# A change to a kernel

A Trainium2 kernel in raw Bass. Each change is traced through the code before it is run; then its result is given, and at the end why.

## The reference

~~~python
import numpy as np
import jax
import jax.numpy as jnp
def _softmax(x, axis=-1):
    return jax.nn.softmax(x, axis=axis)
def _gelu(x):
    return jax.nn.gelu(x, approximate=True)
def _silu(x):
    return jax.nn.silu(x)
def _sigmoid(x):
    return jax.nn.sigmoid(x)
def _layernorm(x, axis=-1, eps=1e-05):
    m = jnp.mean(x, axis=axis, keepdims=True)
    v = jnp.var(x, axis=axis, keepdims=True)
    return (x - m) / jnp.sqrt(v + eps)
def _scatter_add(tgt, idx, src, axis=0):
    return tgt.at[idx].add(src)
def _segment_sum(src, seg, n):
    return jax.ops.segment_sum(src, seg, n)
kernel_name = 'mk_cond_resid_d2_seqx_r4_352840'
def setup_inputs(seed: int=0):
    np.random.seed(seed)
    _w = jnp.asarray
    def _rec_inputs():
        import jax
        import jax.numpy as jnp
        _rk = jax.random.key(seed)
        x = 8.748e-05 + 1 * jax.random.normal(jax.random.fold_in(_rk, 1), (4, 512, 512), jnp.float32)
        _lenS = 512 - jax.random.randint(jax.random.fold_in(_rk, 7), (4,), 0, max(1, 512 // 4) + 1, jnp.int32)
        _lenS2 = 512 - jax.random.randint(jax.random.fold_in(_rk, 8), (4,), 0, max(1, 512 // 4) + 1, jnp.int32)
        fside_BxSx1_0 = -0.00499425 + 1.0058 * jax.random.normal(jax.random.fold_in(_rk, 11), (4, 512, 1), jnp.float32)
        cond_2048 = 0.00513981 + 1.0024 * jax.random.normal(jax.random.fold_in(_rk, 12), (4, 512), jnp.float32)
        return (x, fside_BxSx1_0, cond_2048)
    x, fside_BxSx1_0, cond_2048 = _rec_inputs()
    def _L0_cond_setup():
        import jax, jax.numpy as jnp
        import numpy as np
        G, N, K = (16, 512, 5120)
        key = jax.random.key(seed)
        k1, k2, k3 = jax.random.split(key, 3)
        return {'emb_s': jax.random.normal(k1, (G, N, 1), dtype=jnp.float32), 'emb_t': jax.random.normal(k2, (G, 1, N), dtype=jnp.float32), 'attention_weights': jax.random.normal(k3, (G, N, N), dtype=jnp.float32), 'k': K}
    _L0_cond_all = _L0_cond_setup()
    _L0_cond_in = {k: v for k, v in _L0_cond_all.items() if k in ()}
    del _L0_cond_all
    def _L1_cond_setup():
        import jax, jax.numpy as jnp
        import numpy as np
        DIM = 512
        H = 16
        DH = 128
        INNER = H * DH
        MLP = 4 * DIM
        B, T = (2, 512)
        EPS = 1e-06
        def _ln(x):
            mu = jnp.mean(x, axis=-1, keepdims=True)
            var = jnp.var(x, axis=-1, keepdims=True)
            return (x - mu) * jax.lax.rsqrt(var + EPS)
        key = jax.random.key(seed)
        ks = jax.random.split(key, 12)
        s = 0.02
        return {'x': jax.random.normal(ks[0], (B, T, DIM), jnp.float32), 'timestep_embed': jax.random.normal(ks[1], (B, DIM), jnp.float32), 'ada_w': jax.random.normal(ks[2], (DIM, 6 * DIM), jnp.float32) * s, 'ada_b': jnp.zeros((6 * DIM,), jnp.float32), 'qkv_w': jax.random.normal(ks[3], (DIM, 3 * INNER), jnp.float32) * s, 'qkv_b': jnp.zeros((3 * INNER,), jnp.float32), 'out_w': jax.random.normal(ks[4], (INNER, DIM), jnp.float32) * s, 'out_b': jnp.zeros((DIM,), jnp.float32), 'ffn_w1': jax.random.normal(ks[5], (DIM, MLP), jnp.float32) * s, 'ffn_b1': jnp.zeros((MLP,), jnp.float32), 'ffn_w2': jax.random.normal(ks[6], (MLP, DIM), jnp.float32) * s, 'ffn_b2': jnp.zeros((DIM,), jnp.float32)}
    _L1_cond_all = _L1_cond_setup()
    _L1_cond_in = {k: v for k, v in _L1_cond_all.items() if k in ('ada_w', 'ada_b', 'qkv_w', 'qkv_b', 'out_w', 'out_b', 'ffn_w1', 'ffn_b1', 'ffn_w2', 'ffn_b2')}
    del _L1_cond_all
    return {'x': x, 'fside_BxSx1_0': fside_BxSx1_0, 'cond_2048': cond_2048, 'L1_cond_ada_w': _L1_cond_in['ada_w'], 'L1_cond_ada_b': _L1_cond_in['ada_b'], 'L1_cond_qkv_w': _L1_cond_in['qkv_w'], 'L1_cond_qkv_b': _L1_cond_in['qkv_b'], 'L1_cond_out_w': _L1_cond_in['out_w'], 'L1_cond_out_b': _L1_cond_in['out_b'], 'L1_cond_ffn_w1': _L1_cond_in['ffn_w1'], 'L1_cond_ffn_b1': _L1_cond_in['ffn_b1'], 'L1_cond_ffn_w2': _L1_cond_in['ffn_w2'], 'L1_cond_ffn_b2': _L1_cond_in['ffn_b2']}
def reference(x, fside_BxSx1_0, cond_2048, L1_cond_ada_w, L1_cond_ada_b, L1_cond_qkv_w, L1_cond_qkv_b, L1_cond_out_w, L1_cond_out_b, L1_cond_ffn_w1, L1_cond_ffn_b1, L1_cond_ffn_w2, L1_cond_ffn_b2):
    import jax
    import jax.numpy as jnp
    def _L0_cond_ref(emb_s, emb_t, attention_weights, k):
        import jax, jax.numpy as jnp
        import numpy as np
        G, N, K = (16, 512, 5120)
        g, n = (emb_s.shape[0], emb_s.shape[1])
        adj = emb_s * emb_t
        att = jax.nn.softmax(attention_weights, axis=-1) * (1.0 / np.sqrt(n).astype(np.float32))
        adj = adj * att
        diag = jnp.arange(n)
        adj = adj.at[:, diag, diag].set(-jnp.inf)
        flat = adj.reshape(g, n * n)
        _, idx = jax.lax.top_k(flat, k)
        rows = jnp.arange(g)[:, None]
        out = jnp.zeros((g, n * n), dtype=adj.dtype).at[rows, idx].set(1.0)
        return out.reshape(g, n, n)
    def _L1_cond_ref(x, timestep_embed, ada_w, ada_b, qkv_w, qkv_b, out_w, out_b, ffn_w1, ffn_b1, ffn_w2, ffn_b2):
        import jax, jax.numpy as jnp
        import numpy as np
        DIM = 512
        H = 16
        DH = 128
        INNER = H * DH
        MLP = 4 * DIM
        B, T = (2, 512)
        EPS = 1e-06
        def _ln(x):
            mu = jnp.mean(x, axis=-1, keepdims=True)
            var = jnp.var(x, axis=-1, keepdims=True)
            return (x - mu) * jax.lax.rsqrt(var + EPS)
        Bc, Tc, D = x.shape
        ada = (timestep_embed @ ada_w + ada_b)[:, None, :]
        shift1, scale1, gate1, shift2, scale2, gate2 = jnp.split(ada, 6, axis=-1)
        x1 = _ln(x) * (1.0 + scale1) + shift1
        qkv = (x1 @ qkv_w + qkv_b).reshape(Bc, Tc, 3, H, DH)
        q, k, v = (qkv[:, :, 0], qkv[:, :, 1], qkv[:, :, 2])
        scale = DH ** (-0.5)
        attn = jnp.einsum('bthd,bshd->bhts', q, k) * scale
        attn = jax.nn.softmax(attn, axis=-1)
        attn_out = jnp.einsum('bhts,bshd->bthd', attn, v).reshape(Bc, Tc, INNER)
        attn_out = attn_out @ out_w + out_b
        x = x + gate1 * attn_out
        x2 = _ln(x) * (1.0 + scale2) + shift2
        h = jax.nn.gelu(x2 @ ffn_w1 + ffn_b1, approximate=False)
        x = x + gate2 * (h @ ffn_w2 + ffn_b2)
        return x
    x = x + _L0_cond_ref(fside_BxSx1_0, cond_2048[:, None, :], x, 5120)
    x = x + _L1_cond_ref(x, cond_2048, L1_cond_ada_w, L1_cond_ada_b, L1_cond_qkv_w, L1_cond_qkv_b, L1_cond_out_w, L1_cond_out_b, L1_cond_ffn_w1, L1_cond_ffn_b1, L1_cond_ffn_w2, L1_cond_ffn_b2)
    return x
_drawn_inputs = setup_inputs
def setup_inputs(seed=0):
    import zlib
    import numpy as np
    out = dict(_drawn_inputs(seed))
    spreads = {'L1_cond_ada_b': (0.0, 0.363),
     'L1_cond_qkv_b': (0.0, 0.385),
     'L1_cond_out_b': (0.0, 0.359),
     'L1_cond_ffn_b1': (0.0, 0.672),
     'L1_cond_ffn_b2': (0.0, 0.361)}
    factors = {}
    for name, (base, spread) in spreads.items():
        noise = np.random.default_rng([zlib.crc32(name.encode()), seed]).standard_normal(out[name].shape)
        drawn = base * np.exp(spread * noise) if base else spread * noise
        out[name] = jnp.asarray(drawn.astype(out[name].dtype))
    for name, factor in factors.items():
        out[name] = (out[name] * factor).astype(out[name].dtype)
    return out
~~~

## The kernel

This version passes the check below. Parts that the changes do not touch are left out, as marked.

~~~python
from contextlib import ExitStack
import numpy as np
import concourse.bass as bass
from concourse import mybir
F32 = mybir.dt.float32
F32R = mybir.dt.float32r
I32 = mybir.dt.int32
U16 = mybir.dt.uint16
BF16 = mybir.dt.bfloat16
F16 = mybir.dt.float16
ALU = mybir.AluOpType
ACT = mybir.ActivationFunctionType
AX = mybir.AxisListType
P = 128
B, T, D = 4, 512, 512
H, DH = 16, 128
F = 2048
KTOP = 5120
EPS = 1e-6
SCALE = DH ** -0.5
C = D // P
NT = T // P
KC = F // P
HALF = 1024
QUAD = 4
NHALF = 48
NQKV = 24
NUNIT = 12
STEPS = 32
# ... lines 30 to 35 stand in the diff
for _name, _n in (("bq", H), ("bk", H), ("bv", H), ("ob", C), ("b1", KC), ("b2", C),
                  ("ada_b", 6 * C), ("s", B * NT), ("cond", C * B)):
    COLS[_name] = (_at, _at + _n)
# ... lines 39 to 52 stand in the diff
    for q in range(QUAD):
        for j in range(2):
            place[v_half(q, j)] = (0, j)
    for h in range(H):
        place[qk_half(h)] = (1, h % 2)
    for n in range(NQKV, NHALF):
        place[n] = ((n - NQKV) // 2 % 2, n % 2)
# ... lines 60 to 62 left out
def qk_half(h):
    if h < 2:
        return 2 + h
    if h < 14:
        return 4 + 6 * ((h - 2) // 4) + 2 + (h - 2) % 4
    return 22 + h - 14
PLACE = places()
def block_kernel(nc, x, cond, weights, ada_w, cols, out):
    ctx = ExitStack()
    with ctx:
        here = [(nc.sbuf_base + 31) // 32 * 32]
        def at(name, shape, dt, offset):
            return nc.alloc_sbuf_tensor_at(name, shape, dt, offset=offset)
        def room(nbytes):
            offset = here[0]
            here[0] += (nbytes + 31) // 32 * 32
            assert here[0] <= nc.sbuf_usable_end, here[0]
            return offset
        def new(name, shape, dt):
            n = 4 if dt in (F32, F32R, I32) else 2
            for s in shape[1:]:
# ... lines 84 to 105 stand in the diff
        eqm = at("eqm", [P, NT * T], BF16, pt_at + NT * T * 4)
        gtm = at("gtm", [P, NT * T], BF16, pt_at + NT * T * 6)
        v_at = room(2 * 2 * NT * T * 4)
        v = at("v", [P, 2, 2, NT, QUAD * DH], F32R, v_at)
        yT = at("yT", [P, C, T], F32, v_at)
        z = at("z", [P, NT, D], F32, v_at + 8192)
# ... lines 112 to 117 stand in the diff
        halves = new("halves", [P, P], F16)
        before = new("before", [P, P], F16)
        ada = new("ada", [P, 6 * C, B], F32)
        ada1 = new("ada1", [P, 2 * C], F32)
        ada2 = new("ada2", [P, 4 * C], F32)
        scur = new("scur", [P, NT], F32)
# ... lines 124 to 129 stand in the diff
        meanvar = new("meanvar", [P, NT, 2], F32)
        var = new("var", [P, NT], F32)
        std = new("std", [P, NT], F32)
        rstd = new("rstd", [P, NT], F32)
        newt = new("newt", [P, NT], F32)
        cand = new("cand", [P, 1], F32)
        ncand = new("ncand", [P, 1], F32)
        bit = new("bit", [P, 1], F32)
        nhbit = new("nhbit", [P, 1], F32)
        step_up = new("step_up", [P, 1], F32)
        found = new("found", [P, 1], F32)
        cnt_v = new("cnt_v", [P, 1], F16)
        cnt_s = new("cnt_s", [P, 1], F16)
        n_gt = new("n_gt", [P, 1], F16)
        n_eq = new("n_eq", [P, 1], F16)
        need = new("need", [P, 1], F32)
        rank0 = new("rank0", [P, 1], F32)
# ... lines 147 to 156 stand in the diff
        ada_done = sem("ada_done")
        q_done, k_done, v_done, pv_done = sem("q_done"), sem("k_done"), sem("v_done"), sem("pv_done")
        q_hi, k_hi, v_hi, o_hi = sem("q_hi"), sem("k_hi"), sem("v_hi"), sem("o_hi")
        q_lo, k_lo, v_lo, o_lo = sem("q_lo"), sem("k_lo"), sem("v_lo"), sem("o_lo")
        scores, nbias_ready, exp_done, prob_ready = (sem("scores"), sem("nbias_ready"),
                                                     sem("exp_done"), sem("prob_ready"))
        pt_done, pt_hi, pt_lo = sem("pt_done"), sem("pt_hi"), sem("pt_lo")
        y_done, y_gated, y_back = sem("y_done"), sem("y_gated"), sem("y_back")
        var_ready, std_ready, z_ready = sem("var_ready"), sem("std_ready"), sem("z_ready")
        zt_done, xt_hi, xt_lo = sem("zt_done"), sem("xt_hi"), sem("xt_lo")
        f_done, g_done, h_hi, h_lo = sem("f_done"), sem("g_done"), sem("h_hi"), sem("h_lo")
        y2_done, y2_gated, y2_back, out_ready = (sem("y2_done"), sem("y2_gated"), sem("y2_back"),
                                                 sem("out_ready"))
        xmax_ready, xexp_done, adj_ready, diag_done = (sem("xmax_ready"), sem("xexp_done"),
                                                       sem("adj_ready"), sem("diag_done"))
# ... lines 172 to 177 stand in the diff
        STORE_CREDIT = 16
        Y2_CREDIT = C
        block = ctx.enter_context(nc.Block())
        x_seq = x.rearrange("b (p i) d -> b p (i d)", p=P)
        out_seq = out.rearrange("b (p i) d -> b p (i d)", p=P)
        def seq(view, b):
            return view[b] if isinstance(b, int) else view[bass.ds(b, 1)].rearrange("a p n -> (a p) n")
        def wait_apart(eng, signal, value):
            eng.wait_ge(signal, value)
            eng.sem_inc(waits_met, 1)
        def w_wait(eng, b, n):
            eng.wait_ge(w_ready, b * NHALF + (n + 1 + W_CREDIT))
        @block.sync
        def _(sp):
            pairs = weights.rearrange("(m s) p n -> m s p n", s=2)
            def load_halves(b, lo, hi):
                with sp.Fori(lo // 2, hi // 2) as m:
                    for slot in range(2):
                        wait_apart(sp, w_ready, b * NHALF + m * 2 + (slot + W_CREDIT - 1))
# ... lines 197 to 205 stand in the diff
                    .then_inc(out_stored, 16)
            def sequence(b, first=False, last=False):
                load_halves(b, 0, 4)
                if not first:
                    store(b - 1)
                load_halves(b, 4, 8)
# ... lines 212 to 220 stand in the diff
            sequence(0, first=True)
            with sp.Fori(1, B - 1) as b:
# ... lines 223 to 225 left out
            sp.wait_ge(out_stored, 16 * B + STORE_CREDIT)
        @block.gpsimd
        def _(pool):
# ... lines 229 to 238 left out
            def clear_diagonal(t):
                wait_apart(pool, adj_ready, t + 1)
                nc.gpsimd.affine_select(out=adj[:, :, :], in_=adj[:, :, :], compare_op=ALU.not_equal,
                                        fill=minus_inf, base=0, pattern=[[-1, NT], [1, T]],
                                        channel_multiplier=-NT).then_inc(diag_done, 1)
            def split_lo(b, n):
                region, half = PLACE[n]
                span = slice(half * HALF, (half + 1) * HALF)
                pool.wait_ge(w_hi, b * NHALF + (n + 1))
                nc.gpsimd.tensor_tensor(w[:, region, 1, span], wraw[:, n % 2, :],
                                        w[:, region, 0, span].bitcast(F32), ALU.subtract)\
# ... lines 250 to 256 stand in the diff
            with pool.Fori(0, B - 1) as b:
                sequence(b)
            sequence(B - 1, last=True)
        @block.scalar
        def _(act_e):
# ... lines 262 to 279 stand in the diff
                                         bias=shift[:, c:c + 1], scale=scale1[:, c:c + 1]).then_inc(xt_hi, 1)
            def split_hi(b, n, freed, count):
                region, half = PLACE[n]
                act_e.wait_ge(freed, count)
                act_e.wait_ge(raw_in[n % 2], b * (16 * NHALF // 2) + 16 * (n // 2 + 1))
# ... lines 285 to 323 left out
            def head(b, h, last):
                for i in range(NT):
                    act_e.wait_ge(nbias_ready, b * (H * NT) + (h * NT + i + 1))
                    nc.scalar.activation(prob[:, i, :], bank[i][:, :], ACT.Exp, bias=nbias[:, i:i + 1],
                                         scale=SCALE, accum_out=rowsum[:, i:i + 1]).then_inc(exp_done, 1)
                if h + 1 < H:
                    qk_part(b, h + 1)
                if h + 2 < H:
                    split_qk(b, h + 2)
                elif h == 14:
                    split_unit(b, 1)
# ... lines 335 to 346 stand in the diff
                nc.scalar.activation(act[:, 0, h, :], bank[6][:, :], ACT.Identity, bias=col("bv", h))\
                    .then_inc(o_hi, 1)
            def sequence(b, last=False):
                split_qk(b, 0)
                split_qk(b, 1)
                for idx in range(QUAD):
                    v_part(b, idx)
                split_v(b, 1)
# ... lines 355 to 362 stand in the diff
                        topk_count(b + 1, step + 1)
                split_unit(b, 2)
                for u in range(1, 4):
# ... lines 366 to 372 stand in the diff
                    if f >= 4:
                        act_e.wait_ge(h_lo, b * KC + (f - 3))
                    nc.scalar.activation(tmp[:, f % 4, :], bank[4 + f % 4][:, :], ACT.Gelu,
                                         bias=col("b1", f)).then_inc(g_done, 1)
                    nc.scalar.activation(act[:, 0, f, :], bank[4 + f % 4][:, :], ACT.Gelu,
                                         bias=col("b1", f)).then_inc(h_hi, 1)
                    if f % 4 == 3:
                        split_unit(b, 4 + f // 4 + 2)
                for u in range(4):
                    for r in range(4):
# ... lines 383 to 398 stand in the diff
        @block.vector
        def _(dve):
            V = nc.vector
# ... lines 402 to 408 stand in the diff
                V.memset(bit[:, :], TOP_BIT)
                V.memset(nhbit[:, :], -TOP_BIT / 2)
                V.memset(ncand[:, :], 0.5 - TOP_BIT).then_inc(cand_ready, 1)
                dve.drain()
# ... lines 413 to 425 stand in the diff
                                    ALU.mult, ALU.mult)
            def topk_adj(t):
                dve.drain()
                dve.wait_ge(tb_in, t * 16 + 16)
                for i in range(NT):
# ... lines 431 to 447 stand in the diff
                dve.drain()
                if step % LEVEL != LEVEL - 1:
# ... lines 450 to 456 stand in the diff
                if step < LEVEL:
                    V.tensor_scalar(low[:, :], keys16[:, :, 1], found[:, :], float(1 << 17),
                                    ALU.subtract, ALU.mult)
                    dve.drain()
                    V.tensor_tensor(low[:, :], low[:, :], keys16[:, :, 0], ALU.add)
                    dve.drain()
                    start_level(t, step + 1)
                else:
                    with nc.allow_low_precision(reason=EXACT):
                        V.tensor_scalar(eqm[:, :], low[:, :], found[:, :], None, op0=ALU.is_equal, op1=ALU.add,
                                        accum_out=n_eq[:, :])
                        V.tensor_scalar(gtm[:, :], low[:, :], found[:, :], None, op0=ALU.is_gt, op1=ALU.add,
# ... lines 469 to 476 stand in the diff
                V.scalar_tensor_tensor(eqm[:, :], rank, need[:, :], eqm[:, :], ALU.is_le, ALU.mult)
# ... lines 478 to 485 stand in the diff
                for i in range(NT):
                    V.bn_stats(stats[:, i, part, :], src[:, i, lo:hi])
            def normalise(k, src, parts):
                dve.drain()
                for i in range(NT):
                    V.bn_aggr(meanvar[:, i, :], stats[:, i, 0:parts, :].rearrange("p a s -> p (a s)"))
                dve.drain()
                V.tensor_scalar(var[:, :], meanvar[:, :, 1], EPS, None, ALU.add).then_inc(var_ready, 1)
                dve.wait_ge(std_ready, k + 1)
                V.reciprocal(rstd[:, :], std[:, :])
                dve.drain()
                V.tensor_tensor(newt[:, :], rstd[:, :], rstd[:, :], ALU.mult)
                dve.drain()
                V.tensor_tensor(newt[:, :], newt[:, :], var[:, :], ALU.mult)
                dve.drain()
                V.tensor_scalar(newt[:, :], newt[:, :], -0.5, 1.5, ALU.mult, ALU.add)
                dve.drain()
                V.tensor_tensor(rstd[:, :], rstd[:, :], newt[:, :], ALU.mult)
                dve.drain()
                for i in range(NT):
                    V.tensor_scalar(z[:, i, :], src[:, i, :], meanvar[:, i, 0:1], rstd[:, i:i + 1],
                                    ALU.subtract, ALU.mult).then_inc(z_ready, 1)
# ... lines 508 to 515 left out
            def v_part(b, idx):
                dve.wait_ge(v_hi, b * H + (idx + 1))
                bk = bank[4 + idx] if idx < 4 else bank[7]
                V.tensor_tensor(v[:, (idx // 4) % 2, 1, idx % 4, :], bk[:, :],
                                v[:, (idx // 4) % 2, 0, idx % 4, :].bitcast(F32), ALU.subtract).then_inc(v_lo, 1)
            def biased_lo(dst, src, bias, hi):
                return V.scalar_tensor_tensor(dst, src, bias, hi.bitcast(F32), ALU.add, ALU.subtract)
            def qk_part(b, h):
                dve.wait_ge(q_hi, b * H + (h + 1))
# ... lines 525 to 530 stand in the diff
                    if i < NT:
                        dve.wait_ge(scores, b * (H * NT) + (tile + i + 1))
                        V.reduce_max(rowmax[:, i:i + 1], bank[i][:, :], AX.X)
                    if i:
                        dve.wait_ge(exp_done, b * (H * NT) + (tile + i))
                        V.reciprocal(rinv[:, i - 1:i], rowsum[:, i - 1:i])
                    dve.drain()
                    if i < NT:
                        V.tensor_scalar(nbias[:, i:i + 1], rowmax[:, i:i + 1], -SCALE, None, ALU.mult)\
                            .then_inc(nbias_ready, 1)
                    if i:
                        V.tensor_scalar(prob[:, i - 1, :], prob[:, i - 1, :], rinv[:, i - 1:i], None, ALU.mult)\
# ... lines 543 to 562 stand in the diff
                                ALU.add, ALU.mult).then_inc(gated, 1)
# ... lines 564 to 567 left out
            def sequence(b, last=False):
                src = ada[:, 2 * C:6 * C, b] if isinstance(b, int) else \
                    ada[:, 2 * C:6 * C, bass.ds(b, 1)].rearrange("p c a -> p (c a)")
                V.tensor_copy(ada2[:, :], src)
                for idx in range(QUAD):
# ... lines 573 to 583 stand in the diff
                def attn_gate(u):
                    gate(y_done, y_gated, b, u, "ob", ada2[:, 0:C])
                def mlp_gate(u):
                    gate(y2_done, y2_gated, b, u, "b2", ada2[:, 3 * C:4 * C])
                def add_back(back, base, u):
                    dve.wait_ge(back, b * C + (u + 1))
                    part = slice(u * P, (u + 1) * P)
                    return V.tensor_tensor(x2[:, :, part], base[:, :, part],
                                           bank[u][:, :].rearrange("p (i j) -> p i j", i=NT), ALU.add)
                attn_gate(0)
                for u in range(1, 4):
                    for r in range(4):
                        step_at(("out", u, r))
                        if u > 1 and r == 0:
# ... lines 598 to 606 stand in the diff
                normalise(b * 2 + 1, x2, 2)
                modulate(b * 2 + 1, ada2[:, C:2 * C], ada2[:, 2 * C:3 * C])
# ... lines 609 to 616 left out
                for u in range(4):
                    for r in range(4):
# ... lines 619 to 633 stand in the diff
            def next_modulation(t):
                src = ada[:, 0:2 * C, t] if isinstance(t, int) else \
                    ada[:, 0:2 * C, bass.ds(t, 1)].rearrange("p c a -> p (c a)")
                V.tensor_copy(ada1[:, :], src)
            dve.wait_ge(small_in, 16)
# ... lines 639 to 646 stand in the diff
            ada_b = small[:, COLS["ada_b"][0]:COLS["ada_b"][1]]
            V.tensor_tensor(ada[:, :, :], bank[0][:, 0:6 * C * B].rearrange("p (m b) -> p m b", b=B),
                            ada_b.unsqueeze(2).to_broadcast([P, 6 * C, B]), ALU.add)
            dve.drain()
# ... lines 651 to 653 left out
            dve.drain()
# ... lines 655 to 664 left out
        def _(pe):
# ... lines 666 to 668 left out
                return pe.matmul(dst, w_lo_ap, x_hi_ap, start=False, stop=last)
# ... lines 670 to 682 stand in the diff
                for c in range(C):
                    for i in range(NT):
                        ins = pe.transpose(bank[c][:, i * P:(i + 1) * P], z[:, i, c * P:(c + 1) * P], ident[:, :])
                    ins.then_inc(zt_done, 1)
# ... lines 687 to 707 left out
            def qk_proj(b, h):
                w_wait(pe, b, qk_half(h))
                for which, bk, done in ((0, bank[4], q_done), (1, bank[5], k_done)):
                    if h == 0:
                        pe.wait_ge(v_lo, b * H + (which + 1))
                    for c in range(C):
                        part = slice((h % 2) * HALF + c * 2 * P + which * P, (h % 2) * HALF + c * 2 * P + which * P + P)
# ... lines 715 to 727 stand in the diff
                    wide(b, "out", 0, 0, 12, y_done)
                pe.wait_ge(prob_ready, b * (H * NT) + (h * NT + NT))
                for j in range(NT):
                    for i in range(NT):
# ... lines 732 to 737 stand in the diff
                q, m = h // QUAD, h % QUAD
                if m == 0:
                    pe.wait_ge(v_lo, b * H + 4 * (q + 1))
                pe.wait_ge(o_lo, b * H + (h + 1))
                for j in range(NT):
                    pe.wait_ge(pt_lo, b * (H * NT) + (h * NT + j + 1))
                    part = slice(m * P, (m + 1) * P)
                    ins = mm3(bank[6][:, :], v[:, q % 2, 0, j, part], v[:, q % 2, 1, j, part],
                              probT[:, 0, j, :], probT[:, 1, j, :], j == 0, j == NT - 1)
                ins.then_inc(pv_done, 1)
# ... lines 748 to 752 left out
            def wide(b, phase, u, lo, hi, done):
                unit = (0 if phase == "out" else 8) + u
                for kc in range(lo, hi):
# ... lines 756 to 766 left out
                    if kc == KC - 1:
                        ins.then_inc(done, 1)
            def between(b, place, last):
                if last:
                    return
                if place in SLOTS:
                    take_total(b + 1, SLOTS[place])
# ... lines 774 to 779 stand in the diff
                    unit = 4 + f // 4
                    part = slice(c * T + (f % 4) * P, c * T + (f % 4 + 1) * P)
                    return mm3(bank[4 + f % 4][:, :], w[:, unit % 2, 0, part], w[:, unit % 2, 1, part],
                               xT[:, 0, c, :], xT[:, 1, c, :], c == 0, c == C - 1)
                for c in range(C):
                    if c % 2 == 0:
                        w_wait(pe, b, NQKV + 8 + c // 2)
# ... lines 787 to 792 left out
                for f in range(4, KC):
                    if f % 4 == 0:
                        w_wait(pe, b, NQKV + 2 * (4 + f // 4) + 1)
# ... lines 796 to 798 left out
                    ins.then_inc(f_done, 1)
                    between(b, ("mlp_in", f // 4, f % 4), last)
            def sequence(b, last=False):
# ... lines 802 to 808 stand in the diff
                    for r in range(4):
# ... lines 810 to 816 left out
                mlp_in(b, last)
# ... lines 818 to 824 stand in the diff
                    pe.wait_ge(xt_lo, b * (2 * C) + 3 * C)
                transpose_back(b, 3, y2_gated, y2_back)
# ... lines 827 to 850 left out
    halves = np.empty((NHALF, P, HALF), qkv_w.dtype)
    for h in range(H):
        one = np.concatenate([q[:, :, h * DH:(h + 1) * DH], q[:, :, n + h * DH:n + (h + 1) * DH]], axis=2)
        halves[qk_half(h)] = pack(one)
    for g in range(H // QUAD):
        one = pack(q[:, :, 2 * n + g * QUAD * DH:2 * n + (g + 1) * QUAD * DH])
        halves[v_half(g, 0)], halves[v_half(g, 1)] = one[:, :HALF], one[:, HALF:]
# ... lines 858 to 888 left out
~~~

## The check

Each version is built for the chip and then run in the instruction-level simulator with its race detector on. The run must end, and the outputs must be finite and agree with the reference within bounds. A version can fail by a data race, a semaphore race, a deadlock, NaN or inf, wrong values, a read of memory that it has not written, or a refusal by the build. The simulator fills memory that was never written with NaN and refuses most reads of bytes that still belong to an earlier tile.

## Change 1, to the kernel above

~~~diff
--- before.py
+++ after.py
@@ -30,6 +30,8 @@
 LEVEL = 16
 NCOUNT = T * T // P // 2
 EXACT = "counts up to 2048 are exact in float16"
+FIRST_TOTAL = 5
+HEAD_STEPS = H - 1 - FIRST_TOTAL
 TOP_BIT = float(1 << (LEVEL - 1))
 COLS = {}
 _at = 0
@@ -39,14 +41,14 @@
     _at += _n
 NCOLS = _at
 def bisection_slots():
-    places = [("out", u, r) for u in range(1, 4) for r in range(4)][1:]
-    places += [("mlp_in", u, r) for u in range(4) for r in range(4)][3:]
+    places = [("out", u, r) for u in range(1, 4) for r in range(4)][1:-1]
+    places += [("mlp_in", u, r) for u in range(4) for r in range(4) if (u or r == 3) and (u == 0 or r)]
     places += [("mlp_out", u, r) for u in range(4) for r in range(4)]
-    del places[LEVEL]
-    return {place: step for step, place in enumerate(places[:STEPS])}
+    del places[LEVEL - HEAD_STEPS]
+    return {place: HEAD_STEPS + n for n, place in enumerate(places[:STEPS - HEAD_STEPS])}
 SLOTS = bisection_slots()
-RANK_SLOT = ("mlp_out", 2, 2)
-LN1_SLOT = ("mlp_out", 3, 3)
+RANK_SLOT = ("mlp_out", 1, 0)
+LN1_SLOT = ("mlp_out", 3, 1)
 ADA_STEP = 8
 def places():
     place = {}
@@ -84,22 +86,20 @@
                 n *= s
             return at(name, shape, dt, room(n))
         xm = new("xm", [P, NT, D], F32)
-        xn = new("xn", [P, NT, D], F32)
-        xt_at = room(2 * C * T * 4)
-        xT = at("xT", [P, 2, C, T], F32R, xt_at)
-        adj = at("adj", [P, NT, T], F32, xt_at)
-        adj_bits = adj[:, :, :].rearrange("p i d -> p (i d)").bitcast(I32)
-        flip = at("flip", [P, NT * T], I32, xt_at + NT * T * 4)
+        adj = new("adj", [P, NT, D], F32)
+        rank = adj[:, :, :].rearrange("p i d -> p (i d)")
+        keys = rank.bitcast(I32)
+        keys16 = rank.bitcast(U16).rearrange("p (n s) -> p n s", s=2)
+        xT = new("xT", [P, 2, C, T], F32R)
         wraw = new("wraw", [P, 2, HALF], F32)
         w = new("w", [P, 2, 2, 2 * HALF], F32R)
         qk = new("qk", [P, 2, 2, T], F32R)
         act_at = room(2 * KC * T * 4)
         act = at("act", [P, 2, KC, T], F32R, act_at)
         adaw = at("adaw", [P, C, 6 * D], F32, act_at)
-        prob = new("prob", [P, NT, T], F32)
-        rank = prob[:, :, :].rearrange("p i d -> p (i d)")
-        keys = rank.bitcast(I32)
-        keys16 = rank.bitcast(U16).rearrange("p (n s) -> p n s", s=2)
+        prob_at = room(NT * T * 4)
+        prob = at("prob", [P, NT, T], F32, prob_at)
+        xr = at("xr", [P, NT, D], F32, prob_at)
         pt_at = room(2 * NT * T * 4)
         probT = at("probT", [P, 2, NT, T], F32R, pt_at)
         low = at("low", [P, NT * T], F32, pt_at)
@@ -112,6 +112,9 @@
         x2 = at("x2", [P, NT, D], F32, v_at + 16384)
         tmp = at("tmp", [P, 4, T], F32, v_at + 24576)
         tb = new("tb", [P, T], F32)
+        flip = tb[:, :].bitcast(I32)
+        passed_v = tb[:, :].bitcast(BF16)
+        passed_s = new("passed_s", [P, NCOUNT], BF16)
         small = new("small", [P, NCOLS], F32)
         ident = new("ident", [P, P], F32)
         ones = new("ones", [P, P], F16)
@@ -124,6 +127,7 @@
         rowmax = new("rowmax", [P, NT], F32)
         nbias = new("nbias", [P, NT], F32)
         nxmax = new("nxmax", [P, NT], F32)
+        nxsum = new("nxsum", [P, NT], F32)
         rowsum = new("rowsum", [P, NT], F32)
         rinv = new("rinv", [P, NT], F32)
         stats = new("stats", [P, NT, 2, 6], F32)
@@ -147,10 +151,12 @@
         def col(name, i):
             return small[:, COLS[name][0] + i:COLS[name][0] + i + 1]
         bank = [ctx.enter_context(nc.psum_tensor(f"bank{i}", [P, 512], F32)) for i in range(8)]
-        total = bank[3]
+        def total(step):
+            return bank[7 if step < HEAD_STEPS else 3]
         def sem(name):
             return ctx.enter_context(nc.semaphore(name))
         small_in, ada_in, xn_in, tb_in = sem("small_in"), sem("ada_in"), sem("xn_in"), sem("tb_in")
+        xr_in = sem("xr_in")
         raw_in = [sem("raw_in0"), sem("raw_in1")]
         ident_zero, consts_ready = sem("ident_zero"), sem("consts_ready")
         w_hi, w_ready = sem("w_hi"), sem("w_ready")
@@ -172,6 +178,7 @@
         cand_ready, counted_v, counted_s, total_ready = (sem("cand_ready"), sem("counted_v"),
                                                          sem("counted_s"), sem("total_ready"))
         ties_counted, ranks_ready, xm_ready = sem("ties_counted"), sem("ranks_ready"), sem("xm_ready")
+        y2_added = sem("y2_added")
         out_stored = sem("out_stored")
         waits_met = sem("waits_met")
         W_CREDIT = 2
@@ -197,9 +204,11 @@
                         src = pairs[bass.ds(m, 1), slot].rearrange("a p n -> (a p) n")
                         sp.dma_start(wraw[:, slot, :], src).then_inc(raw_in[slot], 16)
             def load_x(b):
-                sp.dma_start(xn[:, :, :].rearrange("p i d -> p (i d)"), seq(x_seq, b)).then_inc(xn_in, 16)
+                sp.dma_start(rank, seq(x_seq, b)).then_inc(xn_in, 16)
                 row = cond[b:b + 1, :] if isinstance(b, int) else cond[bass.ds(b, 1), :]
                 sp.dma_start(tb[:, :], row.to_broadcast([P, T])).then_inc(tb_in, 16)
+            def load_x_again(b):
+                sp.dma_start(xr[:, :, :].rearrange("p i d -> p (i d)"), seq(x_seq, b)).then_inc(xr_in, 16)
             def store(b):
                 wait_apart(sp, out_ready, b + 1)
                 sp.dma_start(seq(out_seq, b), x2[:, :, :].rearrange("p i d -> p (i d)"))\
@@ -212,9 +221,14 @@
                 if not last:
                     wait_apart(sp, xm_ready, b + 1)
                     load_x(b + 1)
-                load_halves(b, 8, NHALF)
+                load_halves(b, 8, NQKV + 6)
+                if not last:
+                    wait_apart(sp, pt_done, b * (H * NT) + H * NT)
+                    load_x_again(b + 1)
+                load_halves(b, NQKV + 6, NHALF)
             sp.sem_inc(out_stored, STORE_CREDIT)
             load_x(0)
+            load_x_again(0)
             sp.dma_start(small[:, :], cols).then_inc(small_in, 16)
             for c in range(C):
                 sp.dma_start(adaw[:, c, :], ada_w[c * P:(c + 1) * P, :]).then_inc(ada_in, 16)
@@ -250,7 +264,7 @@
                     .then_inc(w_ready, 1)
             def sequence(b, last=False):
                 for n in range(NHALF):
-                    if n == NQKV + 4 and not last:
+                    if n == qk_half(5) and not last:
                         clear_diagonal(b + 1)
                     split_lo(b, n)
             clear_diagonal(0)
@@ -262,18 +276,19 @@
             def topk_exp(t):
                 act_e.wait_ge(xmax_ready, t + 1)
                 for i in range(NT):
-                    ins = nc.scalar.activation(adj[:, i, :], xn[:, i, :], ACT.Exp, bias=nxmax[:, i:i + 1],
-                                               accum_out=rowsum[:, i:i + 1])
+                    ins = nc.scalar.activation(adj[:, i, :], adj[:, i, :], ACT.Exp, bias=nxmax[:, i:i + 1],
+                                               accum_out=nxsum[:, i:i + 1])
                 ins.then_inc(xexp_done, 1)
             def topk_count(t, step):
                 src = keys16[:, NCOUNT:, 1] if step < LEVEL else low[:, NCOUNT:]
                 act_e.wait_ge(cand_ready, t * STEPS + (step + 1))
                 with nc.allow_low_precision(reason=EXACT):
-                    nc.scalar.activation(gtm[:, 0:NCOUNT], src, ACT.Sign, bias=ncand[:, :],
+                    nc.scalar.activation(passed_s[:, :], src, ACT.Sign, bias=ncand[:, :],
                                          accum_out=cnt_s[:, :]).then_inc(counted_s, 1)
-            def ln(k, shift, scale1):
+            def ln_root(k):
                 act_e.wait_ge(var_ready, k + 1)
                 nc.scalar.activation(std[:, :], var[:, :], ACT.Sqrt).then_inc(std_ready, 1)
+            def ln_hi(k, shift, scale1):
                 for c in range(C):
                     act_e.wait_ge(zt_done, k * C + (c + 1))
                     nc.scalar.activation(xT[:, 0, c, :], bank[c][:, :], ACT.Identity,
@@ -335,12 +350,14 @@
                 for j in range(NT):
                     act_e.wait_ge(pt_done, b * (H * NT) + (h * NT + j + 1))
                     nc.scalar.copy(probT[:, 0, j, :], bank[j][:, :]).then_inc(pt_hi, 1)
-                if h == H - 2 and not last:
-                    topk_exp(b + 1)
                 if h + QUAD < H:
                     v_part(b, h + QUAD)
                     if h in (3, 7):
                         split_v(b, h // QUAD + 2)
+                if h == 1 and not last:
+                    topk_exp(b + 1)
+                if FIRST_TOTAL <= h + 1 < H and not last:
+                    topk_count(b + 1, h + 1 - FIRST_TOTAL)
                 if h == 13:
                     split_unit(b, 0)
                 act_e.wait_ge(pv_done, b * H + (h + 1))
@@ -355,8 +372,6 @@
                 qk_part(b, 0)
                 for h in range(H):
                     head(b, h, last)
-                if not last:
-                    topk_count(b + 1, 0)
                 def next_count(place):
                     step = SLOTS.get(place)
                     if not last and step is not None and step + 1 < STEPS:
@@ -366,7 +381,8 @@
                     for r in range(4):
                         next_count(("out", u, r))
                     split_unit(b, u + 2)
-                ln(b * 2 + 1, ada2[:, C:2 * C], ada2[:, 2 * C:3 * C])
+                ln_root(b * 2 + 1)
+                ln_hi(b * 2 + 1, ada2[:, C:2 * C], ada2[:, 2 * C:3 * C])
                 for f in range(KC):
                     next_count(("mlp_in", f // 4, f % 4))
                     act_e.wait_ge(f_done, b * KC + (f + 1))
@@ -383,16 +399,19 @@
                         next_count(("mlp_out", u, r))
                     if u < 2:
                         split_unit(b, 8 + u + 2)
+                        if u == 1 and not last:
+                            ln_root(b * 2 + 2)
                     elif u == 2 and not last:
                         split_v(b + 1, 0)
                 if not last:
-                    ln(b * 2 + 2, ada1[:, 0:C], ada1[:, C:2 * C])
+                    ln_hi(b * 2 + 2, ada1[:, 0:C], ada1[:, C:2 * C])
             act_e.wait_ge(small_in, 16)
             topk_exp(0)
             for step in range(STEPS):
                 topk_count(0, step)
             split_v(0, 0)
-            ln(0, ada1[:, 0:C], ada1[:, C:2 * C])
+            ln_root(0)
+            ln_hi(0, ada1[:, 0:C], ada1[:, C:2 * C])
             with act_e.Fori(0, B - 1) as b:
                 sequence(b)
             sequence(B - 1, last=True)
@@ -402,7 +421,7 @@
             def count(t, step):
                 src = keys16[:, :NCOUNT, 1] if step < LEVEL else low[:, :NCOUNT]
                 with nc.allow_low_precision(reason=EXACT):
-                    V.tensor_scalar(eqm[:, 0:NCOUNT], src, cand[:, :], None, op0=ALU.is_ge, op1=ALU.add,
+                    V.tensor_scalar(passed_v, src, cand[:, :], None, op0=ALU.is_ge, op1=ALU.add,
                                     accum_out=cnt_v[:, :]).then_inc(counted_v, 1)
             def start_level(t, step):
                 V.memset(cand[:, :], TOP_BIT)
@@ -413,13 +432,13 @@
                 count(t, step)
             def topk_rowmax(t):
                 dve.wait_ge(xn_in, t * 16 + 16)
-                V.tensor_reduce(nxmax[:, :], xn[:, :, :], AX.X, ALU.max, negate=True).then_inc(xmax_ready, 1)
+                V.tensor_reduce(nxmax[:, :], adj[:, :, :], AX.X, ALU.max, negate=True).then_inc(xmax_ready, 1)
                 src = small[:, COLS["s"][0]:COLS["s"][1]].rearrange("p (b i) -> p b i", b=B)
                 V.tensor_copy(scur[:, :], src[:, t, :] if isinstance(t, int) else
                               src[:, bass.ds(t, 1), :].rearrange("p a i -> p (a i)"))
             def topk_softmax(t):
                 dve.wait_ge(xexp_done, t + 1)
-                V.reciprocal(rinv[:, :], rowsum[:, :])
+                V.reciprocal(rinv[:, :], nxsum[:, :])
                 dve.drain()
                 for i in range(NT):
                     V.tensor_scalar(adj[:, i, :], adj[:, i, :], rinv[:, i:i + 1], float(np.float32(T ** -0.5)),
@@ -431,17 +450,22 @@
                     ins = V.scalar_tensor_tensor(adj[:, i, :], tb[:, :], scur[:, i:i + 1], adj[:, i, :],
                                                  ALU.mult, ALU.mult)
                 ins.then_inc(adj_ready, 1)
-            def topk_flip(t):
-                dve.wait_ge(diag_done, t + 1)
-                V.tensor_scalar(flip[:, :], adj_bits, 31, -(1 << 31), ALU.arith_shift_right, ALU.bitwise_or)
-            def topk_keys(t):
-                dve.drain()
-                V.tensor_tensor(keys, adj_bits, flip[:, :], ALU.bitwise_xor)
-                dve.drain()
-                start_level(t, 0)
+            def topk_keys(t, lo, hi):
+                if lo == 0:
+                    dve.wait_ge(diag_done, t + 1)
+                for i in range(lo, hi):
+                    part = keys[:, i * T:(i + 1) * T]
+                    V.tensor_scalar(flip, part, 31, -(1 << 31), ALU.arith_shift_right, ALU.bitwise_or)
+                    dve.drain()
+                    V.tensor_tensor(part, part, flip, ALU.bitwise_xor)
+                    dve.drain()
             def topk_step(t, step):
+                topk_move(t, step)
+                if step % LEVEL != LEVEL - 1:
+                    count(t, step + 1)
+            def topk_move(t, step):
                 dve.wait_ge(total_ready, t * STEPS + (step + 1))
-                V.tensor_scalar(step_up[:, :], total[:, 0:1], float(KTOP - P * NCOUNT // 2) - 0.5, bit[:, :],
+                V.tensor_scalar(step_up[:, :], total(step)[:, 0:1], float(KTOP - P * NCOUNT // 2) - 0.5, bit[:, :],
                                 ALU.is_gt, ALU.mult)
                 dve.drain()
                 V.scalar_tensor_tensor(cand[:, :], step_up[:, :], nhbit[:, :], cand[:, :], ALU.add, ALU.add)
@@ -450,7 +474,6 @@
                     V.tensor_scalar(ncand[:, :], cand[:, :], -1.0, 0.5, ALU.mult, ALU.add).then_inc(cand_ready, 1)
                     V.tensor_scalar(bit[:, :], bit[:, :], 0.5, None, ALU.mult)
                     V.tensor_scalar(nhbit[:, :], nhbit[:, :], 0.5, None, ALU.mult)
-                    count(t, step + 1)
                     return
                 V.tensor_scalar(found[:, :], cand[:, :], -0.5, None, ALU.add)
                 dve.drain()
@@ -469,8 +492,8 @@
                                         accum_out=n_gt[:, :]).then_inc(ties_counted, 1)
             def topk_mask(t):
                 dve.wait_ge(ranks_ready, t + 1)
-                V.tensor_scalar(need[:, :], total[:, 0:1], -1.0, float(KTOP), ALU.mult, ALU.add)
-                V.tensor_copy(rank0[:, :], total[:, 1:2])
+                V.tensor_scalar(need[:, :], bank[3][:, 0:1], -1.0, float(KTOP), ALU.mult, ALU.add)
+                V.tensor_copy(rank0[:, :], bank[3][:, 1:2])
                 dve.drain()
                 V.tensor_tensor_scan(rank, eqm[:, :], eqm[:, :], rank0[:, :], ALU.add, ALU.max)
                 dve.drain()
@@ -478,8 +501,9 @@
                 dve.drain()
                 V.tensor_tensor(gtm[:, :], gtm[:, :], eqm[:, :], ALU.add)
                 dve.drain()
+                dve.wait_ge(xr_in, t * 16 + 16)
                 V.tensor_tensor(xm[:, :, :].rearrange("p i d -> p (i d)"),
-                                xn[:, :, :].rearrange("p i d -> p (i d)"), gtm[:, :], ALU.add)\
+                                xr[:, :, :].rearrange("p i d -> p (i d)"), gtm[:, :], ALU.add)\
                     .then_inc(xm_ready, 1)
                 dve.drain()
             def row_stats(src, part, lo, hi):
@@ -525,6 +549,19 @@
                 biased_lo(qk[:, 0, 1, :], bank[4][:, :], col("bq", h), qk[:, 0, 0, :]).then_inc(q_lo, 1)
                 dve.wait_ge(k_hi, b * H + (h + 1))
                 biased_lo(qk[:, 1, 1, :], bank[5][:, :], col("bk", h), qk[:, 1, 0, :]).then_inc(k_lo, 1)
+            def topk_under_head(t, h):
+                if h == 0:
+                    topk_rowmax(t)
+                elif h == 2:
+                    topk_softmax(t)
+                    topk_adj(t)
+                elif h == 3:
+                    topk_keys(t, 0, 2)
+                elif h == 4:
+                    topk_keys(t, 2, NT)
+                    start_level(t, 0)
+                elif h < H - 1 and h >= FIRST_TOTAL:
+                    count(t, h + 1 - FIRST_TOTAL)
             def head(b, h, last):
                 tile = h * NT
                 for i in range(NT + 1):
@@ -543,20 +580,18 @@
                             .then_inc(prob_ready, 1)
                 if h + 1 < H:
                     qk_part(b, h + 1)
-                elif not last:
-                    topk_flip(b + 1)
+                if FIRST_TOTAL <= h < H - 1 and not last:
+                    topk_move(b + 1, h - FIRST_TOTAL)
                 for j in range(NT):
                     dve.wait_ge(pt_hi, b * (H * NT) + (tile + j + 1))
                     V.tensor_tensor(probT[:, 1, j, :], bank[j][:, :], probT[:, 0, j, :].bitcast(F32),
                                     ALU.subtract).then_inc(pt_lo, 1)
                 if h + QUAD < H:
                     v_part(b, h + QUAD)
-                if h == H - 2 and not last:
-                    topk_softmax(b + 1)
+                if not last:
+                    topk_under_head(b + 1, h)
                 dve.wait_ge(o_hi, b * H + (h + 1))
                 biased_lo(act[:, 1, h, :], bank[6][:, :], col("bv", h), act[:, 0, h, :]).then_inc(o_lo, 1)
-                if h == H - 2 and not last:
-                    topk_adj(b + 1)
             def gate(done, gated, b, u, bias, gates):
                 dve.wait_ge(done, b * C + (u + 1 + (Y2_CREDIT if done is y2_done else 0)))
                 V.tensor_scalar(yT[:, u, :], bank[4 + u][:, :], col(bias, u), gates[:, u:u + 1],
@@ -573,11 +608,7 @@
                     v_part(b, idx)
                 qk_part(b, 0)
                 for h in range(H):
-                    if h == H - 2 and not last:
-                        topk_rowmax(b + 1)
                     head(b, h, last)
-                if not last:
-                    topk_keys(b + 1)
                 def step_at(place):
                     if not last and place in SLOTS:
                         topk_step(b + 1, SLOTS[place])
@@ -598,9 +629,9 @@
                             attn_gate(u - 1)
                         if r == 2:
                             add_back(y_back, xm, u - 1)
+                attn_gate(3)
                 dve.drain()
                 row_stats(x2, 0, 0, 3 * P)
-                attn_gate(3)
                 add_back(y_back, xm, 3)
                 dve.drain()
                 row_stats(x2, 1, 3 * P, D)
@@ -619,15 +650,16 @@
                         step_at(("mlp_out", u, r))
                         if u and r == 0:
                             mlp_gate(u - 1)
-                        if u and r == 2 and (last or u < 3):
+                        if (u, r) in ((1, 2), (2, 3)):
                             add_back(y2_back, x2, u - 1)
+                        if u == 3 and r == 0:
+                            add_back(y2_back, x2, 2).then_inc(y2_added, 1)
                         if not last and ("mlp_out", u, r) == RANK_SLOT:
                             topk_mask(b + 1)
+                            next_modulation(b + 1)
+                            row_stats(xm, 0, 0, D)
+                            normalise(b * 2 + 2, xm, 1)
                 if not last:
-                    next_modulation(b + 1)
-                    row_stats(xm, 0, 0, D)
-                    add_back(y2_back, x2, 2)
-                    normalise(b * 2 + 2, xm, 1)
                     modulate(b * 2 + 2, ada1[:, 0:C], ada1[:, C:2 * C])
                 mlp_gate(3)
                 add_back(y2_back, x2, 3).then_inc(out_ready, 1)
@@ -639,8 +671,8 @@
             topk_rowmax(0)
             topk_softmax(0)
             topk_adj(0)
-            topk_flip(0)
-            topk_keys(0)
+            topk_keys(0, 0, NT)
+            start_level(0, 0)
             for step in range(STEPS):
                 topk_step(0, step)
             dve.wait_ge(ada_done, 1)
@@ -670,13 +702,13 @@
             def take_total(t, step):
                 pe.wait_ge(counted_v, t * STEPS + (step + 1))
                 pe.wait_ge(counted_s, t * STEPS + (step + 1))
-                pe.matmul(total[:, 0:1], ones[:, :], cnt_v[:, :], start=True, stop=False)
-                pe.matmul(total[:, 0:1], halves[:, :], cnt_s[:, :], start=False, stop=True)\
+                pe.matmul(total(step)[:, 0:1], ones[:, :], cnt_v[:, :], start=True, stop=False)
+                pe.matmul(total(step)[:, 0:1], halves[:, :], cnt_s[:, :], start=False, stop=True)\
                     .then_inc(total_ready, 1)
             def take_ranks(t):
                 pe.wait_ge(ties_counted, t + 1)
-                pe.matmul(total[:, 0:1], ones[:, :], n_gt[:, :], start=True, stop=True)
-                pe.matmul(total[:, 1:2], before[:, :], n_eq[:, :], start=True, stop=True)\
+                pe.matmul(bank[3][:, 0:1], ones[:, :], n_gt[:, :], start=True, stop=True)
+                pe.matmul(bank[3][:, 1:2], before[:, :], n_eq[:, :], start=True, stop=True)\
                     .then_inc(ranks_ready, 1)
             def transpose_z(k):
                 pe.wait_ge(z_ready, k * NT + NT)
@@ -715,13 +747,17 @@
                         ins = mm3(bk[:, :], w[:, 1, 0, part], w[:, 1, 1, part], xT[:, 0, c, :], xT[:, 1, c, :],
                                   c == 0, c == C - 1)
                     ins.then_inc(done, 1)
-            def head(b, h):
+            def head(b, h, last):
                 pe.wait_ge(q_lo, b * H + (h + 1))
                 pe.wait_ge(k_lo, b * H + (h + 1))
                 for i in range(NT):
                     rows = slice(i * P, (i + 1) * P)
                     mm3(bank[i][:, :], qk[:, 0, 0, rows], qk[:, 0, 1, rows], qk[:, 1, 0, :], qk[:, 1, 1, :],
                         True, True).then_inc(scores, 1)
+                step = h - FIRST_TOTAL
+                if 0 <= step < HEAD_STEPS and not last:
+                    pe.wait_ge(v_lo, b * H + min(h + QUAD, H))
+                    take_total(b + 1, step)
                 if h + 1 < H:
                     qk_proj(b, h + 1)
                 if h == H - 1:
@@ -732,6 +768,8 @@
                         ins = pe.transpose(bank[j][:, i * P:(i + 1) * P], prob[:, i, j * P:(j + 1) * P], ident[:, :])
                     ins.then_inc(pt_done, 1)
                 if h + QUAD < H:
+                    if step >= 0 and not last:
+                        pe.wait_ge(cand_ready, (b + 1) * STEPS + (step + 2))
                     v_tile(b, h + QUAD)
                 if h == H - 1:
                     wide(b, "out", 0, 12, KC - 1, y_done)
@@ -774,6 +812,7 @@
                 if place == RANK_SLOT:
                     take_ranks(b + 1)
                 if place == LN1_SLOT:
+                    pe.wait_ge(y2_added, b + 1)
                     transpose_z(b * 2 + 2)
             def mlp_in(b, last):
                 def mm(f, c):
@@ -802,7 +841,7 @@
                 first_v_tiles(b)
                 qk_proj(b, 0)
                 for h in range(H):
-                    head(b, h)
+                    head(b, h, last)
                 wide(b, "out", 1, 0, 4, y_done)
                 wide(b, "out", 0, KC - 1, KC, y_done)
                 for u in range(1, 4):
@@ -818,7 +857,7 @@
                 for u in range(4):
                     for r in range(4):
                         wide(b, "mlp_out", u, 4 * r, 4 * r + 4, y2_done)
-                        if u and r == (2 if u == 3 else 1):
+                        if (u, r) in ((1, 1), (2, 3), (3, 0)):
                             transpose_back(b, u - 1, y2_gated, y2_back)
                         between(b, ("mlp_out", u, r), last)
                 if not last:
~~~

### Trace

1. The hunks in order.
- Constants: FIRST_TOTAL=5, HEAD_STEPS=16-1-5=10.
- SLOTS rebuilt; RANK_SLOT and LN1_SLOT move to (mlp_out,1,0) and (mlp_out,3,1).
- SBUF: `xn` goes; `adj` gets its own room and carries keys/rank; `xr` aliases `prob`; `flip` and `passed_v` alias `tb`; `passed_s` and `nxsum` are new.
- PSUM: `total(step)` is bank 7 for steps 0..9, else bank 3.
- Semaphores `xr_in`, `y2_added`.
- SP: x goes into adj, then `load_x_again` after a `pt_done` wait at half 30.
- Pool: clear_diagonal moves to n=qk_half(5)=9.
- ACT: exp at head 1, counts at heads 4..14, `ln` split in root and hi.
- DVE: `topk_under_head`, `topk_move`, chunked keys, earlier attn_gate(3), mask and normalise at (1,0).
- PE: take_total in heads 5..14, waits on v_lo and cand_ready, new transpose_back places.

2. Space, in bytes.
- xm 8192, adj 8192, xT 16384, wraw 8192, w 32768, qk 8192, act 65536, prob 8192, pt 16384, v 32768: 204800.
- tb and passed_s add 4096: 208896.
- small 512 (128 columns), ident 512, three F16 squares 768, ada 384, ada1 32, ada2 64: 211168.
- 24 small tiles at 32 add 768, stats 192: 212128.
- 208 KiB is 212992, so 864 remain. It fits unless `sbuf_base` lies more than about 800 past the 16 KiB scratch, which is not printed.
- `passed_v`: 512 fp32 = 1024 bf16 = NCOUNT.

3. Step numbering.
- Out places (1,1)..(3,2) are 10, mlp_in 10, mlp_out 16. `del places[6]` drops (out,2,3).
- The 22 kept: out (1,1)..(2,2) = 10..15, (3,0)..(3,2) = 16..18, mlp_in (0,3) = 19, then 20..28, mlp_out (0,0)..(0,2) = 29..31.
- DVE counts: 0 at head 4, then h-4 for h 5..14, so 1..10. ACT: `FIRST_TOTAL <= h + 1 < H` gives h 4..14, steps 0..10. PE totals and DVE moves 0..9 at h 5..14.
- At (out,1,1) PE takes 10, DVE moves 10 and counts 11, ACT counts 11. cand_ready gains 2 from start_level and 30 from moves, 32 per t. All agree.

4. Can bank 7 collide with the v tiles?
- Head 5: PE waits `v_lo` b*16+9. Tile 8 was its last user and DVE's v_part(8) follows ACT's v_hi, so nobody reads the bank.
- PE writes total 0; v_tile(9) waits cand_ready (b+1)*32+2. DVE raises that on the ncand write, after reading bank 7 and draining.
- Head 11: v_tile(15) waits for step 6's move. Head 12: v_lo 16 closes it. Head 14: total 9 is read by move 9.
- wide("out",3) writes bank 7 only after take_total(10) at (out,1,1), whose counted_v comes after move 9. Ordered.

5. Do those waits form a cycle at head 5?
- PE's take_total(0) needs counted_v and counted_s of step 0. DVE issues start_level in head 4 after v_part(8) and before its o_hi wait; ACT counts before its pv_done wait of head 4. Neither needs PE beyond v_tile(8), which has no new wait (step = -1).
- In head 5 DVE moves after qk_part(6), whose projection PE issues right after the total; DVE waits pt_hi only later. PE's transpose needs prob_ready, raised before the move. No cycle. Head 14 has the same form without a v_tile.

6. The chain at heads 0 to 4.
- SP loads x(b+1) after halves 0..7. Half 7 waits for half 5, split by ACT before head 0. xm_ready b+1 is already met.
- DVE head 0 takes rowmax; ACT head 1 waits xmax_ready and exponentiates in place; DVE head 2 waits xexp_done, reads `nxsum`, writes `rinv`. That head's prob scalings that read rinv are covered by DVE's `pt_hi` waits, which follow PE's wait on `prob_ready`, and head 3 rewrites it after drains.
- `adj_ready` rises in DVE head 2. Pool waits for it after half 8, which ACT splits in head 2 before anything of DVE head 3.
- Half 9 is needed by qk_proj(5), in PE head 4. DVE head 3 waits diag_done, which Pool can give. Closed.

7. Are `tb` and `adj` overwritten too soon?
- topk_adj reads tb in head 2; flip is first written in head 3, on the same engine, after drains. Each chunk drains after writing flip and after the xor; passed_v comes after start_level's drain.
- The next DMA into adj and tb waits for xm_ready. By then the last scan, the counts on DVE and the ACT reads (through counted_s, PE, total_ready) are past.
- ACT writes passed_s, so no cross-engine scratch is shared. Steps 0..10 under the heads read only keys16 in adj, so probT is not touched. `low` is first written at step 15, at (out,2,2), after PE's last PV: DVE waited o_hi of head 15, behind pv_done.

8. `xr` over `prob`.
- SP waits pt_done b*64+64. That is PE's last read of prob, after ACT's and DVE's writes through prob_ready.
- Halves up to 29 are loaded before it and heads 13 and 14 split only 23..27, so nothing in the heads needs half 30.
- topk_mask waits xr_in (b+1)*16+16. The next exp into prob follows nbias_ready from DVE, behind the mask. One DMA on xr_in is in flight at a time, and for t=0 the load stands before the loop.

9. Bank 3 in the out phase.
- Total 10 is written after PE waited for pt_lo of head 15. Total 18 at (3,2) is read by DVE before attn_gate(3), and transpose_back 3 waits for that gate.
- Moving attn_gate(3) ahead of the drain leaves row_stats behind a drain that follows add_back(2).

10. Does DVE's early normalise deadlock at (mlp_out,1,0)?
- ties_counted rises at step 31, (0,2); PE's take_ranks at (1,0) meets it. DVE ran mlp_gate(0) before the mask, so PE's transpose_back(0) at (1,1) proceeds.
- normalise waits std_ready. ACT reaches ln_root after split_unit(b,11), which takes the region of unit 9 and so needs PE past (1,3). PE needs no more from DVE there: transpose_back(1) is at (2,3). ACT gets to its root, DVE resumes. The freed count inside split_unit is left out.
- z and ada1 are overwritten: their old readers, transpose_z(2b+1) and LN 2b, are past through xt_hi and xt_lo. xm's last printed reader is add_back(y_back, xm, 3); lines 609 to 616 are left out but stand before this loop.

11. Banks 0..3 at LN1_SLOT.
- DVE: add_back 0 at (1,2), 1 at (2,3), 2 at (3,0) with y2_added. PE: transposes at (1,1), (2,3), (3,0), each before or at the same place.
- PE at (3,1) waits y2_added b+1, then transposes z into 0..3; bank 3's ranks were read in the mask. transpose_back 3 waits xt_lo b*8+12, the count after LN 2b+2.
- In the last sequence y2_added rises with no waiter and the add at (3,0) is still made, so x2 is whole.

12. Weighing. No fault was followed to a failure. The riskiest new access is the bank 7 total between v tiles, closed by `pe.wait_ge(cand_ready, (b + 1) * STEPS + (step + 2))` and the v_lo wait. What remains uncertain is the 864 bytes of space and the left-out lines. The forecast is a pass.

Verdict before the run: it passes the check (chance of passing: 83 in 100).

### Result

The version passed the check.

## Why change 1 passed

A near version gave wrong values:

~~~text
output 0 (4, 512, 512): relative error 7.293e-02 (under 2e-2 is asked for); farthest at (2, 272, 499): 1.5263268947601318 for 3.689718246459961
~~~

From that version to this one:

~~~diff
--- before.py
+++ after.py
@@ -128,4 +128,5 @@
         nbias = new("nbias", [P, NT], F32)
         nxmax = new("nxmax", [P, NT], F32)
+        nxsum = new("nxsum", [P, NT], F32)
         rowsum = new("rowsum", [P, NT], F32)
         rinv = new("rinv", [P, NT], F32)
@@ -277,5 +278,5 @@
                 for i in range(NT):
                     ins = nc.scalar.activation(adj[:, i, :], adj[:, i, :], ACT.Exp, bias=nxmax[:, i:i + 1],
-                                               accum_out=rowsum[:, i:i + 1])
+                                               accum_out=nxsum[:, i:i + 1])
                 ins.then_inc(xexp_done, 1)
             def topk_count(t, step):
@@ -438,5 +439,5 @@
             def topk_softmax(t):
                 dve.wait_ge(xexp_done, t + 1)
-                V.reciprocal(rinv[:, :], rowsum[:, :])
+                V.reciprocal(rinv[:, :], nxsum[:, :])
                 dve.drain()
                 for i in range(NT):
~~~

The place most likely to break is the sum of x's exponentials. `topk_exp` now runs in ACT's head 1 (`if h == 1 and not last:`), while `topk_softmax` runs at the end of DVE's head 2. Between them ACT issues head 2's four attention exponentials, each with `accum_out=rowsum[:, i:i + 1]`. DVE's head 2 waits for all four through `exp_done` before it reaches `topk_softmax`. With `accum_out=nxsum[:, i:i + 1]` and `V.reciprocal(rinv[:, :], nxsum[:, :])`, x's sums survive that interval.

The near version used `rowsum` for both. `topk_softmax(b + 1)` then divided x's exponentials by the row sums of attention head 2, so the adjacency, its order and the top 5120 changed. Every access was ordered and finite, so the message is a relative error of 7.293e-02 and nothing else. Its farthest point lies in sequence 2, which takes this path; sequence 0 is prepared before the loop with no attention between.

In the kernel before the change both calls stood in head `H - 2`. ACT's next write of `rowsum` waited for `nbias_ready` of head 15, which DVE gives only after `topk_softmax`.

The rule, from the code: a value held across a head needs a buffer that the head does not write.

On a chip. No chip run of this version is shown, and a pass in the simulator leaves that open.

The trace in hindsight. The forecast was right. Step 6 walks the deciding path, from `topk_exp` in ACT head 1 to DVE head 2, and notes that DVE there "reads `nxsum`", which is the reciprocal in `topk_softmax`. It never asks what head 2's exponentials would have done to a shared `rowsum`, and step 12 ranks bank 7 as riskiest instead. Step 2's total recounts to 212128 with 864 left, and step 3's 22 slots recount too. Step 10 rested on the left-out freed count of `split_unit` and on lines 609 to 616; step 2 rested on the unprinted `sbuf_base`. The pass settles both doubts for the build and the simulator.

To carry over. When a producer and its consumer are moved to different trips of a loop, list every write to the buffer between them: waits that order all accesses do not keep the value if the loop's own work writes the same buffer.
